# A change to a kernel

A Trainium2 kernel in raw Bass. Each change is traced through the code before it is run; then its result is given, and at the end why.

## The kernel

This version passes the check below. Parts that the changes do not touch are left out, as marked.

~~~python
from contextlib import ExitStack
import concourse.bass as bass
from concourse import mybir
F32 = mybir.dt.float32
BF16 = mybir.dt.bfloat16
I32 = mybir.dt.int32
ALU = mybir.AluOpType
ACT = mybir.ActivationFunctionType
AX = mybir.AxisListType
P = 128
EPS = 1e-5
NEG_BIG = -1.0e38
CH = 16
# ... lines 14 to 20 left out
BLK = 256
# ... lines 22 to 26 left out
    def __init__(self, x, src, gat_W, w1, w2):
        self.N, self.D = x.shape
        self.E = src.shape[0]
        self.H = gat_W.shape[1]
        self.HD = gat_W.shape[2]
        self.NT = -(-self.N // P)
        self.TAIL = self.N - (self.NT - 1) * P
        self.NX1, self.F1 = w1.shape[0], w1.shape[2]
        self.NX2, self.F2 = w2.shape[0], w2.shape[2]
        self.CAP = -(-5 * self.N // (4 * self.NX2))
        self.CT = -(-self.CAP // P)
        self.HW = self.HD + 1
        self.W = self.H * self.HW + 1
        self.G1 = (2 * self.N + self.NX1 * (TOK1 - 1)) // TOK1
        self.G2 = self.NX2 * -(-self.CAP // TOK2)
        self.ROWS = self.NT * P
        self.BLOCKS = -(-self.E // BLK)
        self.BG = -(-(self.BLOCKS + 1) // P)
        self.PARTS = -(-self.E // P)
        self.PG = -(-self.PARTS // P)
        self.BATCH = -(-(self.BLOCKS + self.NT) // STEPS)
        self.SG = -(-(self.BATCH * STEPS + STEPS) // P)
        self.SUPER = 2 * -(-(self.PARTS + self.N) // (2 * P))
        assert self.ROWS > self.N and self.PG * P <= self.BG * P * (BLK // P)
        assert self.NT == GROUP * GROUP
        self.G1 += self.G1 % 2
        self.G2 += self.G2 % 2
        assert self.D == 2 * P and self.NT % GROUP == 0
class Core:
    def __init__(self, nc, ctx):
        self.nc, self.ctx = nc, ctx
        self.used = []
    def sem(self, name):
        self.used.append(self.nc.alloc_semaphore(name))
        return self.used[-1]
# ... lines 62 to 65 left out
    def sems(self, name, n):
        return [self.sem(f"{name}_{j}") for j in range(n)]
    def sb(self, ctx, name, shape, dt=F32):
        return ctx.enter_context(self.nc.sbuf_tensor(name, shape, dt))
    def ps(self, ctx, name, shape, dt=F32):
        return ctx.enter_context(self.nc.psum_tensor(name, shape, dt))
    def dram(self, name, shape, dt=F32):
        return self.nc.dram_tensor(name, shape, dt, kind="Internal").ap()
class Chain:
    def __init__(self, eng, sem, start=0):
        self.eng, self.sem, self.n = eng, sem, start
    def mark(self, ins):
        ins.then_inc(self.sem, 1)
        self.n = self.n + 1
    def link(self, ins):
        self.mark(ins)
        self.eng.wait_ge(self.sem, self.n)
# ... lines 83 to 85 left out
    def __init__(self, nc, engine, row, depth, lag, top):
        self.nc, self.engine, self.row, self.depth, self.lag, self.top = nc, engine, row, depth, lag, top
        self.at = {}
# ... lines 89 to 97 left out
def staged(eng, steps, stages, depth, tables=()):
    def tick(i, j):
        for s, stage in stages:
            back, slot = (0, j - s) if j >= s else (1, j - s + depth)
            if not isinstance(i, int):
                stage(i - back, slot, i * depth + (j - s), False)
            elif 0 <= i * depth + j - s < steps:
                stage(i - back, slot, i * depth + j - s, i == back)
    def fetch(i):
        for table in tables:
            table.fetch(i)
    rounds = steps // depth
    for i in range(2):
        fetch(i)
        for j in range(depth):
            tick(i, j)
    with eng.Fori(2, rounds) as i:
        fetch(i)
        for j in range(depth):
            tick(i, j)
    if any(lag for lag, _ in stages):
        fetch(rounds)
    for j in range(max(lag for lag, _ in stages)):
        tick(rounds, j)
# ... lines 122 to 125 left out
def setup(k, S, ins, C):
    nc = k.nc
    ld = k.sem("weights_loaded")
# ... lines 129 to 131 left out
    with ExitStack() as ctx:
# ... lines 133 to 138 left out
        pt = k.ps(ctx, "wfb_ps", [P, 4, P])
        block = ctx.enter_context(nc.Block())
        def row(v):
# ... lines 142 to 198 left out
def project_nodes(k, S, C, tag, x_res, rhs, n_out, out_sb, xn_all=None, load_x=None, affine=None, zeroed=(), xn_rows=None):
# ... lines 200 to 206 left out
    tp = k.sem(f"{tag}_rows_transposed")
# ... lines 208 to 213 left out
    with ExitStack() as ctx:
# ... lines 215 to 220 left out
        xn = k.sb(ctx, f"{tag}_xn", [P, GROUP, S.D])
        xT = k.sb(ctx, f"{tag}_xT", [P, GROUP, 2, P])
        pt = k.ps(ctx, f"{tag}_pt", [P, 2, 512])
# ... lines 224 to 228 left out
        def _(sp):
            if load_x is not None:
                sp.wait_ge(xl, 1)
                full, tail = rows_of(load_x, S)
                for g in range(S.NT // GROUP):
                    hi = min((g + 1) * GROUP, S.NT - 1)
# ... lines 235 to 330 left out
                def transpose(j):
                    pe.wait_ge(ln, g * ops + (head + (j + 1) * per_row))
                    if j >= 2:
                        pe.wait_ge(tc, g * GROUP + (j - 1))
                    for c in range(2):
                        last = pe.transpose(pt[:, j % 2, c * P:(c + 1) * P], xn[:, j, c * P:(c + 1) * P],
                                            C.ident[:, :])
                    last.then_inc(tp, 1)
# ... lines 339 to 354 left out
def store_gat_tables(k, S, C, pr, T):
# ... lines 356 to 358 left out
    with ExitStack() as ctx:
        rest = k.sb(ctx, "terms_rest", [P, S.NT, S.H])
        block = ctx.enter_context(nc.Block())
        @block.sync
        def _(sp):
            sp.wait_ge(ca, 3)
            for i in range(S.NT // GROUP):
                a, b = i * GROUP, (i + 1) * GROUP
                sp.dma_start(T.h[a * P:b * P, :].rearrange("(i p) d -> p i d", p=P), pr[:, a:b, 0:S.W]).then_inc(st, 16)
# ... lines 368 to 379 left out
def edge_lists(k, S, ins, T):
    nc = k.nc
    BG = S.BG
    full = S.E // (BLK * P)
    rest = S.BLOCKS - 1 - full * P
    tail = S.E - (S.BLOCKS - 1) * BLK
    assert full == BG - 1 and 0 < rest < P - 1 and 0 < tail < BLK
    pd = k.sem("edge_pads_written")
    ld = k.sem("edge_lists_loaded")
    ch = k.sem("edge_lists_chain")
    st = k.sem("edge_lists_stored")
    with ExitStack() as ctx:
# ... lines 392 to 400 left out
        hi = k.sb(ctx, "src_hi", [P, BG * BLK], BF16)
        lo = k.sb(ctx, "src_lo", [P, BG * BLK], BF16)
        block = ctx.enter_context(nc.Block())
        src, dst = ins["src"], ins["dst"]
        at = full * P * BLK
# ... lines 406 to 409 left out
        def _(pool):
            pool.memset(si[:, full, :], FAR_SRC).then_inc(pd, 1)
            pool.memset(di[:, full, :], FAR_DST).then_inc(pd, 1)
            pool.memset(di[0:1, 0, 0:1], -1).then_inc(pd, 1)
# ... lines 414 to 427 left out
        def _(sp):
            sp.wait_ge(pd, 3)
            for out, data in loads:
                sp.dma_start(out, data, allow_slow_non_contiguous=True).then_inc(ld, 16)
# ... lines 432 to 441 left out
            for n, out, data in stores:
                sp.wait_ge(ch, n)
                sp.dma_start(out, data).then_inc(st, 16)
            sp.wait_ge(st, 16 * len(stores))
        @block.vector
        def _(dve):
# ... lines 448 to 450 left out
            dve.wait_ge(pd, 3)
            dve.wait_ge(ld, 16 * len(loads))
# ... lines 453 to 461 left out
            c.mark(dve.scalar_tensor_tensor(out=flat(low), in0=flat(hi_i), scalar=-float(P), in1=flat(si),
                                            op0=ALU.mult, op1=ALU.add))
            c.mark(dve.scalar_tensor_tensor(out=val[:, :, :], in0=di[:, :, own], scalar=float(S.NT), in1=hi_i[:, :, :],
# ... lines 465 to 515 stand in the diff
    zr = k.sem("zeros_written")
    ch = k.sem("tables_chain")
    io = k.sem("tables_iota")
    rr = k.sem("step_rows_counted")
    bp = k.sem("step_rows_spread")
    bs = k.sem("step_blocks_ready")
# ... lines 522 to 528 left out
    bi = k.sem("unit_parts_ready")
    ub = k.sem("unit_first_spread")
    ws = k.sem("step_windows_stored")
    sg = k.sems("step_rows_gathered", SG)
    sd = k.sem("step_rows_local")
    sv = k.sem("step_rows_stored")
# ... lines 535 to 545 stand in the diff
        e0 = k.sb(ctx, "block_first_window", [1, NB], I32)
        e1 = k.sb(ctx, "block_last_window", [1, NB], I32)
        gf = k.sb(ctx, "window_first", [1, NB])
        gl_f = k.sb(ctx, "window_last", [1, NB])
        row = k.sb(ctx, "step_count_rows", [1, 2, NB])
# ... lines 551 to 558 left out
        sb = k.sb(ctx, "step_block", [P, SG])
# ... lines 560 to 568 left out
        pc = k.sb(ctx, "part_units_summed", [P, PG])
        pl = k.sb(ctx, "part_places", [P, PG], I32)
# ... lines 571 to 602 stand in the diff
            pieces = []
            if lo:
                pieces.append((out[0:1, lo:PG], bass.AP(tensor=dst.tensor, offset=first + lo * P, ap=[[PG * P, 1], [P, PG - lo], [1, 1]])[:, :, 0]))
                pieces.append((out[1:rows, :], bass.AP(tensor=dst.tensor, offset=first + PG * P, ap=[[PG * P, rows - 1], [P, PG], [1, 1]])[:, :, 0]))
# ... lines 607 to 616 left out
        def _(sp):
            ends = dst[0:(NB - 1) * BLK].rearrange("(a b e) -> a b e", a=1, e=BLK)
            last = dst[(NB - 1) * BLK:S.E].rearrange("(a e) -> a e", a=1)
            sp.dma_start(d0[:, 0:NB - 1], ends[:, :, 0], allow_slow_non_contiguous=True).then_inc(ld, 16)
            sp.dma_start(d1[:, 0:NB - 1], ends[:, :, BLK - 1], allow_slow_non_contiguous=True).then_inc(ld, 16)
            sp.dma_start(d0[:, NB - 1:NB], last[:, 0:1]).then_inc(ld, 16)
            sp.dma_start(d1[:, NB - 1:NB], last[:, S.E - (NB - 1) * BLK - 1:]).then_inc(ld, 16)
            sp.wait_ge(pd, 1)
            for out, data in part_loads:
# ... lines 626 to 632 stand in the diff
            sp.wait_ge(us, 16 * PG)
            sp.dma_start(us_r[:, :, :], T.steps[0:NQ * P, :].rearrange("(s p) c -> p s c", p=P),
                         allow_slow_non_contiguous=True).then_inc(ur, 16)
            for j in range(SG):
# ... lines 637 to 643 left out
                                 allow_slow_non_contiguous=True).then_inc(sv, 16)
                sp.wait_ge(xc, j + 1)
# ... lines 646 to 658 stand in the diff
            pool.memset(pe_i[:, 1, :], 1).then_inc(io, 1)
            pool.memset(pe_i[:, 2, :], 0).then_inc(io, 1)
            pool.wait_ge(io, 3)
            pool.memset(pe_i[0:1, 2, 0:1], -1).then_inc(pd, 1)
# ... lines 663 to 665 left out
            for j in range(PG):
                pool.indirect_dma_start(
                    out=T.steps[:, :], out_offset=bass.IndirectOffsetOnAxis(ap=pl[:, j:j + 1], axis=0),
                    in_=pv[:, j, :], in_offset=None).then_inc(us, 16)
            pool.wait_ge(bs, 1)
            for j in range(SG):
# ... lines 672 to 684 stand in the diff
            dve.memset(zero[:, :], 0.0).then_inc(zr, 1)
            c.mark(dve.memset(zrow[:, :], 0.0))
            c.mark(dve.memset(row[:, :, :], 0.0))
# ... lines 688 to 692 left out
            dve.wait_ge(pd, 1)
# ... lines 694 to 699 left out
            dve.nop(nofuse=True).then_inc(ut, 1)
            dve.wait_ge(ld, 64)
# ... lines 702 to 711 left out
            dve.nop(nofuse=True).then_inc(rr, 1)
# ... lines 713 to 715 left out
            dve.nop(nofuse=True).then_inc(ui, 1)
# ... lines 717 to 726 left out
            c.link(dve.tensor_tensor(sw[:, :], kn[:, 0:SG], ss[:, :], ALU.subtract))
            c.link(dve.tensor_scalar(sw[:, :], sw[:, :], float(S.NT - 1), None, ALU.min))
# ... lines 729 to 742 stand in the diff
                                              pg[:, A_COL:A_COL + 2 * NQ].rearrange("p (s c) -> p c s", c=2)[:, a, :], 0.0,
# ... lines 744 to 761 stand in the diff
            c.link(dve.tensor_scalar(w_i[:, :], w_i[:, :], P.bit_length() - 1, None, ALU.arith_shift_right))
            c.mark(dve.tensor_copy(C.swin[:, :], w_i[0:1, :]))
# ... lines 764 to 767 left out
        def _(pe):
# ... lines 769 to 775 left out
            for j in range(SG):
                pe.wait_ge(sg[j], 16)
                if j >= 1:
                    pe.wait_ge(xc, j)
# ... lines 780 to 813 stand in the diff
    NB = S.BATCH
    RING = 4
    FEATS = W - 1
# ... lines 817 to 824 left out
    li = k.sems("gat_sources_loaded", RING)
    lg = k.sems("gat_flags_loaded", RING)
    lt = k.sems("gat_targets_loaded", 2)
    ga = k.sems("gat_rows_gathered", RING)
# ... lines 829 to 833 left out
    vr = k.sem("gat_dst_terms_read")
# ... lines 835 to 838 left out
    cs = k.sem("gat_tile_carries_ready")
# ... lines 840 to 850 left out
    with ExitStack() as ctx:
# ... lines 852 to 885 left out
        def until(eng, sem, value):
            if not isinstance(value, int) or value > 0:
                eng.wait_ge(sem, value)
# ... lines 889 to 902 left out
        def _(sp):
            sp.dma_start(tab[:, :], T.window.rearrange("(b k) -> b k", b=1)).then_inc(wt, 16)
            def turn(n):
                sp.wait_ge(ot, n + 1)
                sp.nop(nofuse=True)
                until(sp, oc, n)
                sp.nop(nofuse=True)
                sp.dma_start_transpose(ob[:, :, :], oT[:, :, :].rearrange("p t e -> p (t e)")).then_inc(tr, 16)
            def slot(n, i, a):
# ... lines 912 to 918 left out
                sp.dma_start(idx[:, b, :], T.idx[bass.ds(n, 1), :, :].rearrange("a p t -> p (a t)")).then_inc(li[b], 16)
# ... lines 920 to 925 left out
                sp.dma_start(lst[:, b, :, :], T.least[:, bass.ds(n * TILES, TILES)].partition_broadcast(H)).then_inc(lg[b], 16)
# ... lines 927 to 933 left out
        def _(pool):
            pool.iota(sel_i[:, :], pattern=[[H, TILES]], base=0, channel_multiplier=-1).then_inc(io, 1)
            def slot(n, i, a):
# ... lines 937 to 942 left out
                for t in range(TILES):
                    pool.indirect_dma_start(
                        out=g[:, b, t, :], out_offset=None, in_=T.h[:, :],
                        in_offset=bass.IndirectOffsetOnAxis(ap=idx[:, b, t:t + 1], axis=0)).then_inc(ga[b], 16)
            rounds(pool, slot, 0)
        @block.scalar
        def _(act):
# ... lines 950 to 970 left out
            def onehots(n, a):
                b = a % RING
                if a >= RING:
                    act.wait_ge(sc, n * STEPS - STEPS * (RING - 1))
                act.wait_ge(tr, n * 16 + 16)
                nc.scalar.copy(o[:, b, :, :], ob[:, :, :]).then_inc(oc, 1)
# ... lines 977 to 1117 left out
        def _(pe):
# ... lines 1119 to 1122 left out
            def factors(j, a):
# ... lines 1124 to 1127 left out
                first = o[0:1, a % RING, 0, :]
# ... lines 1129 to 1197 left out
def gat_finish(k, S, C, acc, x_res, x_dram):
    nc = k.nc
    NT, H, HD, HW, D = S.NT, S.H, S.HD, S.HW, S.D
    NG = NT // GROUP
# ... lines 1202 to 1211 left out
        last = NG - 1
# ... lines 1213 to 1251 left out
        for at in range(0, flat.shape[1], ZCOLS):
# ... lines 1253 to 1256 left out
def gnn_split(k, S, C, T, z, x_res, zb3):
    nc = k.nc
    NG, W = S.NT // GROUP, S.D
# ... lines 1260 to 1300 left out
            def rest(out, data, n, g):
                dve.wait_ge(pc, 3 * g + n)
                dve.tensor_tensor(out[:, :, 0:P], data[:, :, 0:P], zf3[:, g % 2, :, n - 1, :], ALU.subtract)
                return dve.tensor_tensor(out[:, :, P:2 * P], data[:, :, P:2 * P], zb3[:, at(g), n - 1, :], ALU.subtract)
# ... lines 1305 to 1334 left out
def gnn_dense(k, S, C, T, z, x_res, zb3, acc):
    nc = k.nc
    NT, NQ, NC = S.NT, S.SUPER, CHUNKS
# ... lines 1338 to 1342 left out
    HITS = 2
    PAIRS = CHUNK * DUO // HITS
# ... lines 1345 to 1361 left out
    with ExitStack() as ctx:
# ... lines 1363 to 1375 left out
        py = k.ps(ctx, "back_ps", [P, 512])
# ... lines 1377 to 1396 left out
            def load(q):
                if q >= SLOTS:
                    sp.wait_ge(oh, NC // DUO * (q - SLOTS + 1))
                sp.dma_start(ct[:, q % SLOTS, :, :].rearrange("p a u -> p (a u)"), T.codes[q, :, :])\
                  .then_inc(cl[q % SLOTS], 16)
            def turn(q):
                sp.wait_ge(ae, NC * (q + 1))
                if q:
                    sp.wait_ge(te, 16 * q)
                if q >= SLOTS:
                    sp.wait_ge(yf, PARTS * ((q - SLOTS) // 2 + 1))
                sp.dma_start_transpose(AV[:, q % SLOTS, :].rearrange("p (h n) -> p h n", h=NT),
                                       AT[:, q % 2, :, :].rearrange("p h v -> p (h v)")).then_inc(te, 16)
# ... lines 1410 to 1416 left out
        def _(pool):
            pool.iota(i2_i[:, :], pattern=[[1, 2 * P]], base=0, channel_multiplier=0).then_inc(io, 1)
            for s in range(NQ):
# ... lines 1420 to 1422 left out
                pool.indirect_dma_start(
                    out=zfv[:, s % SLOTS, :], out_offset=None, in_=T.zf3[:, :],
                    in_offset=bass.IndirectOffsetOnAxis(ap=C.vnode[:, s:s + 1], axis=0)).then_inc(zg[r % 2], 16)
        @block.vector
        def _(dve):
# ... lines 1428 to 1433 left out
            def onehots(q, r, k, c):
                n = c // DUO % SLOTS
                if c == 0:
                    dve.wait_ge(cl[k % SLOTS], r * 16 + 16)
                until(dve, bu, q * NC + (c + DUO - DUO * SLOTS))
                at = slice(CHUNK * c, CHUNK * (c + DUO))
                for out, w, a in ((ol, P, 1), (oj, NT, 0)):
                    shape = [P, PAIRS, w, HITS]
                    last = dve.tensor_tensor(out[:, n, :, :, :],
                                             ct[:, k % SLOTS, a, at].rearrange("p (u t) -> p u t", t=HITS).unsqueeze(2)
                                             .to_broadcast(shape),
                                             io_b[:, 0:w, :].unsqueeze(1).to_broadcast(shape), ALU.is_equal)
                last.then_inc(oh, 1)
# ... lines 1447 to 1466 left out
            def sums(q, k, c):
                if c == 1 and 2 <= k <= NQ + 1:
                    add_back(q, k)
                if c % 2 and c <= 2 * HALF - 1 and 3 <= k <= NQ + 2:
                    add_front(q, k, c)
                if c == 2 * HALF and 1 <= k <= NQ:
                    sum_back(q, k)
# ... lines 1474 to 1496 left out
        def _(pe):
# ... lines 1498 to 1525 left out
            def front(q, r, k, c):
# ... lines 1527 to 1529 left out
                chunk, first = front_at(k, c)
# ... lines 1531 to 1549 left out
def gnn_finish(k, S, C, T, z, acc, x_res):
    nc = k.nc
    NT = S.NT
    PER = 4
    parts = [(a, min(a + PER, NT)) for a in range(0, NT, PER)]
    xl = k.sems("residual_loaded", NT // GROUP)
    tp = k.sem("front_turned")
# ... lines 1557 to 1559 left out
    with ExitStack() as ctx:
        yfT = z[:, :, :].rearrange("p n d -> p (n d)")[:, NT * P:2 * NT * P]
        y = k.sb(ctx, "front_scaled_sb", [P, 2, PER, P])
        pt = k.ps(ctx, "front_turn_ps", [P, 2, PER, P])
# ... lines 1564 to 1579 left out
        def _(dve):
            for n, (a, b) in enumerate(parts):
                shape = [P, b - a, P]
# ... lines 1583 to 1602 left out
def route(k, S, C, tag, tok, logits, bias, choices, n_exp, capacity, src_of, dst_of, weight, gtab):
    nc = k.nc
    NT, X = S.NT, n_exp
    groups = S.G1 if capacity is None else S.G2
# ... lines 1607 to 1615 left out
    RING = 4
    with ExitStack() as ctx:
# ... lines 1618 to 1636 left out
        gc = k.sb(ctx, f"{tag}_gcmp", [P, groups, X])
        gw = k.sb(ctx, f"{tag}_gw", [P, groups])
        sl_i = k.sb(ctx, f"{tag}_slot_int", [P, NT], I32)
        hi = k.sb(ctx, f"{tag}_slot_tile", [P, choices, NT])
        lo = k.sb(ctx, f"{tag}_slot_lane", [P, choices, NT])
# ... lines 1642 to 1649 left out
        pt = k.ps(ctx, f"{tag}_total_ps", [P, 512])
# ... lines 1651 to 1657 left out
        def _(dve):
# ... lines 1659 to 1670 left out
            if choices == 2:
# ... lines 1672 to 1678 left out
                dve.nop(nofuse=True).then_inc(ex, 1)
# ... lines 1680 to 1684 left out
            else:
                c.link(tt(pv[:, :, :], lg[:, :, :], wide(mx[:, 0, :]), ALU.subtract))
                dve.nop(nofuse=True).then_inc(ex, 1)
# ... lines 1688 to 1696 left out
            dve.nop(nofuse=True).then_inc(mr, 1)
# ... lines 1698 to 1747 left out
            dve.wait_ge(ou, choices * NT)
# ... lines 1749 to 1766 left out
        def _(pe):
# ... lines 1768 to 1770 left out
            pe.matmul(pt[:, 0:NT * X], C.ones[:, :], flat, start=True, stop=True).then_inc(rk, 1)
            for m in range(choices * NT):
# ... lines 1773 to 1779 stand in the diff
    D = S.D
    wl = k.sems(f"{tag}_weights_loaded", 2)
    xl = k.sems(f"{tag}_rows_loaded", 2)
    tp = k.sem(f"{tag}_rows_turned")
# ... lines 1784 to 1788 left out
    ys = k.sems(f"{tag}_out_stored", 2)
    with ExitStack() as ctx:
# ... lines 1791 to 1795 left out
        xT = k.sb(ctx, f"{tag}_rows_T", [P, 2, 2, tok])
        hT = k.sb(ctx, f"{tag}_hidden", [P, FC, tok])
        yo = k.sb(ctx, f"{tag}_out_rows", [P, 2, Q, D])
# ... lines 1799 to 1804 stand in the diff
            def load(i, b, t, first):
                e = expert_of(sp, t)
                if not first:
                    sp.wait_ge(yc, (t - 1) * Q)
                    sp.nop(nofuse=True)
                sp.dma_start(w1s[:, b, :, :], w1[bass.ds(e, 1), :, :].rearrange("a (c p) f -> p (a c) f", p=P)).then_inc(wl[b], 16)
# ... lines 1811 to 1817 stand in the diff
                if t >= 2:
                    pool.wait_ge(tp, 2 * (t - 1))
                for q in range(Q):
                    pool.indirect_dma_start(
                        out=xr[:, t % 2, q, :], out_offset=None, in_=xn[:, :],
                        in_offset=bass.IndirectOffsetOnAxis(ap=src_of[:, t * Q + q:t * Q + q + 1], axis=0)).then_inc(xl[t % 2], 16)
            def put(t):
                pool.wait_ge(yc, (t + 1) * Q)
                for q in range(Q):
                    pool.indirect_dma_start(
                        out=y[:, :], out_offset=bass.IndirectOffsetOnAxis(ap=dst_of[:, t * Q + q:t * Q + q + 1], axis=0),
                        in_=yo[:, t % 2, q, :], in_offset=None).then_inc(ys[t % 2], 16)
# ... lines 1830 to 1835 stand in the diff
                pool.wait_ge(ys[b], 16 * Q * (groups // 2))
        @block.tensor
        def _(pe):
            def turn(i, b, t, first):
                pe.wait_ge(xl[b], i * (16 * Q) + 16 * Q)
                if not (first and b == 0):
                    pe.wait_ge(tc, t * 2)
                for c in range(2):
                    for q in range(Q):
                        last = pe.transpose(px[:, c, q * P:(q + 1) * P], xr[:, b, q, c * P:(c + 1) * P], C.ident[:, :])
                    last.then_inc(tp, 1)
            def hidden(i, b, t, first):
# ... lines 1848 to 1856 left out
            def outs(i, b, t, first):
                pe.wait_ge(hc, t * FC + FC)
                for q in range(Q):
                    if not (first and b == 0 and q < 2):
                        pe.wait_ge(yc, t * Q + (q - 1))
                    for f in range(FC):
# ... lines 1863 to 1869 stand in the diff
                for f in range(FC):
                    act.wait_ge(hp, t * FC + (f + 1))
# ... lines 1872 to 1878 stand in the diff
                for c in range(2):
                    dve.wait_ge(tp, t * 2 + (c + 1))
                    if not first:
                        dve.wait_ge(hp, (t - 1) * FC)
                    dve.tensor_copy(xT[:, b, c, :], px[:, c, 0:tok]).then_inc(tc, 1)
            def outs(i, b, t, first):
                if not first:
                    dve.wait_ge(ys[b], i * (16 * Q))
# ... lines 1887 to 1893 stand in the diff
    parts = NT // GROUP
    gt = k.sems(f"{tag}_rows_taken", parts)
# ... lines 1896 to 1899 left out
    with ExitStack() as ctx:
# ... lines 1901 to 1906 left out
        def load(eng):
            for g in range(parts):
                for n in range(choices):
                    own = rows[n * S.ROWS:(n + 1) * S.ROWS, :].rearrange("(i p) d -> p i d", p=P)
                    at = slice(g * GROUP, (g + 1) * GROUP)
                    eng.dma_start(y[:, n, at, :], own[:, at, :]).then_inc(gt[g], 16)
        @block.vector
        def _(dve):
            c = Chain(dve, ch)
            shape = [P, GROUP, D]
            if guard:
                c.link(dve.memset(lim[:, :], 0.0))
            for g in range(parts):
                at = slice(g * GROUP, (g + 1) * GROUP)
                for n in range(choices):
                    dve.wait_ge(wd, g * choices + n + 1)
# ... lines 1923 to 1929 left out
                    ins = dve.tensor_tensor(x_res[:, at, :], x_res[:, at, :], v, ALU.add)
                    if n == choices - 1:
                        ins.then_inc(dn, 1)
# ... lines 1933 to 1935 left out
        def _(act):
            for g in range(parts):
                act.wait_ge(gt[g], 16 * choices)
# ... lines 1939 to 1966 left out
def gnn_moe_kernel(nc, ins, out):
    S = Shapes(ins["x"], ins["src"], ins["L0_gnn_W"], ins["L0_ffn_W1"], ins["L1_ffn_w1"])
    NT, D, H = S.NT, S.D, S.H
    with ExitStack() as top:
        k = Core(nc, top)
        C, T = Namespace(), Namespace()
        C.ident = k.sb(top, "ident", [P, P])
        C.ones = k.sb(top, "ones", [P, P])
        C.iota = k.sb(top, "iota", [P, P])
        C.upper = k.sb(top, "upper", [P, P])
        C.lower = k.sb(top, "lower", [P, P])
        C.wiota = k.sb(top, "wiota", [P, NT])
        C.eps = k.sb(top, "eps", [P, 1])
        C.one = k.sb(top, "one", [P, 1])
        C.waug = k.sb(top, "w_aug", [P, 2, D + 2 * H])
        C.wfb = k.sb(top, "w_fb", [P, 2, D])
        C.wr = k.sb(top, "w_router", [P, 2, S.NX1])
        C.wg = k.sb(top, "w_gate", [P, 2, S.NX2])
        C.br = k.sb(top, "b_router", [P, S.NX1])
        C.bg = k.sb(top, "b_gate", [P, S.NX2])
        C.gat_bias = k.sb(top, "gat_bias", [P, D])
        C.gnn_bias = k.sb(top, "gnn_bias", [P, D])
        C.gamma = k.sb(top, "gamma", [P, D])
        C.beta = k.sb(top, "beta", [P, D])
        C.in_deg = k.sb(top, "in_deg", [P, NT])
        C.out_deg = k.sb(top, "out_deg", [P, NT])
# ... lines 1993 to 1998 stand in the diff
        T.zf3 = k.dram("zf_piece_rows", [NT * P, 3 * P], BF16)
        T.gnn = k.dram("gnn_part_rows", [S.BG * P * SUB, 2 * P])
        T.gat = k.dram("gat_block_rows", [S.BG * P, 4 * BLK])
        T.idx = k.dram("gat_batch_sources", [S.SG * P // STEPS, P, TILES], I32)
        T.local = k.dram("gat_step_targets", [S.SG * P, BLK], BF16)
        T.flags = k.dram("gat_tile_flags", [S.SG * P * SUB, 2 * P])
        T.least = k.dram("gat_tile_least", [2, S.SG * P * SUB])
        T.window = k.dram("gat_step_windows", [S.SG * P], I32)
        T.hi = k.dram("source_his", [P, S.BG * BLK], BF16)
        T.lo = k.dram("source_los", [P, S.BG * BLK], BF16)
        T.steps = k.dram("unit_steps", [(S.SUPER + 1) * P, 2])
        T.codes = k.dram("unit_codes", [S.SUPER, P, 2 * P], BF16)
        T.xn = k.dram("normal_rows", [S.ROWS, D])
        T.y1 = k.dram("moe1_rows_out", [2 * S.ROWS + S.G1 * TOK1, D])
        T.y2 = k.dram("moe2_rows_out", [S.ROWS + S.G2 * TOK2, D])
# ... lines 2014 to 2020 left out
        with ExitStack() as gat:
            C.adst = k.sb(gat, "a_dst_pieces", [P, NT, 3 * H], BF16)
            with ExitStack() as ctx:
                x0 = k.sb(ctx, "x_in", [P, NT, D])
                pr = k.sb(ctx, "gat_products", [P, NT, D + 2 * H])
                project_nodes(k, S, C, "gat", x0, C.waug, D + 2 * H, pr, load_x=ins["x"], zeroed=[T.y1[0:2 * S.ROWS, :], T.y2[0:S.ROWS, :]])
                store_gat_tables(k, S, C, pr, T)
# ... lines 2028 to 2034 stand in the diff
                weight = k.sb(ctx, f"{tag}_weight", [P, choices, NT])
                gtab = k.sb(ctx, f"{tag}_group_expert", [1, groups], I32)
                with ExitStack() as inner:
                    xn = k.sb(inner, f"{tag}_xn_all", [P, NT, D])
                    logits = k.sb(inner, f"{tag}_raw_logits", [P, NT, X])
                    project_nodes(k, S, C, tag, x_res, rhs, X, logits, xn_all=xn, affine=affine, xn_rows=T.xn)
                    route(k, S, C, tag, tok, logits, bias, choices, X, capacity, src_of, dst_of, weight, gtab)
                per = groups // X
                if capacity is None:
                    def expert_of(eng, t):
                        return eng.value_load(gtab[0:1, bass.ds(t, 1)], min_val=0, max_val=X - 1)
                else:
# ... lines 2047 to 2056 stand in the diff
            project_nodes(k, S, C, "gnn", x_res, C.wfb, D, z)
            gnn_split(k, S, C, T, z, x_res, zb3)
            acc = k.sb(ctx, "back_acc", [P, NT + 1, P])
            gnn_dense(k, S, C, T, z, x_res, zb3, acc)
# ... lines 2061 to 2067 stand in the diff
        "L1_ffn_b2"]
def kernel(**inputs):
    import numpy as np
# ... lines 2071 to 2073 left out
    arrays, ins = {}, {}
    for name in _INS:
        a = np.ascontiguousarray(inputs[name])
        arrays["in_" + name] = a
        ins[name] = nc.dram_tensor("in_" + name, a.shape, mybir.dt.from_np(a.dtype), kind="ExternalInput").ap()
    shape = inputs["x"].shape
# ... lines 2080 to 2083 left out
~~~

## The check

Each version is built for the chip and then run in the instruction-level simulator with its race detector on. The run must end, and the outputs must be finite and agree with the reference within bounds. A version can fail by a data race, a semaphore race, a deadlock, NaN or inf, wrong values, a read of memory that it has not written, or a refusal by the build. The simulator fills memory that was never written with NaN and refuses most reads of bytes that still belong to an earlier tile. The race detector takes semaphore waits and drains, with what follows from them, as order. Queue order serves between TensorE's matmuls and transposes, except in the row-tile case below; on another engine it does not order a compute instruction's write after an earlier compute instruction's read, whatever the distance. It also counts as data races, when nothing orders them, two engines on one PSUM bank and 32-partition quadrant, reads included; two matmuls from different row tiles of one tiling mode into one bank and quadrant; and two Pool instructions in which different Q7 cores both read or both write the same 16 partitions, the cores being counted from each operand's start partition. A wait on an engine's compute instruction covers its earlier compute instructions. Most reads of SBUF or PSUM bytes last written under another tensor's name are refused, padding included.

## Change 1, to the kernel above

~~~diff
--- before.py
+++ after.py
@@ -465,51 +465,119 @@
                                             op0=ALU.mult, op1=ALU.add))
             dve.tensor_scalar(flat(fs), flat(fs), NEG_BIG, None, ALU.mult)
             c.mark(dve.tensor_scalar(flat(fe), flat(fe), NEG_BIG, None, ALU.mult))
-class SourceCount:
-    def __init__(self, k, S, C, T, ctx, out):
-        self.S, self.C, self.T, self.out = S, C, T, out
+class DenseTables:
+    def __init__(self, k, S, C, T, ctx):
+        self.nc, self.S, self.C, self.T = k.nc, S, C, T
         self.steps = S.BG * BLK // CH
+        self.extra = 3
+        assert self.steps == 2 * S.G1 and S.SUPER == S.G1 + 2 * self.extra
         self.ld = k.sem("count_lists_loaded")
         self.tb = k.sem("count_table_ready")
         self.co = k.sem("count_onehots_ready")
         self.cu = k.sem("count_onehots_used")
+        self.rg = k.sems("part_rows_gathered", 2)
+        self.cr = k.sem("codes_local")
+        self.tp = k.sem("codes_turned")
+        self.tc = k.sem("codes_copied")
+        self.cs = k.sems("codes_stored", 2)
         self.hi = k.sb(ctx, "count_hi", [P, S.BG * BLK], BF16)
         self.lo = k.sb(ctx, "count_lo", [P, S.BG * BLK], BF16)
         self.io = k.sb(ctx, "count_iota", [P, P, 2], BF16)
         self.ohl = k.sb(ctx, "count_onehot_lo", [P, 2, CH // 2, P, 2], BF16)
         self.ohh = k.sb(ctx, "count_onehot_hi", [P, 2, CH // 2, S.NT, 2], BF16)
-    def load(self, eng):
-        eng.dma_start(self.hi[:, :], self.T.hi[:, :]).then_inc(self.ld, 16)
-        eng.dma_start(self.lo[:, :], self.T.lo[:, :]).then_inc(self.ld, 16)
+        self.vr = k.sb(ctx, "part_rows", [P, 2, 2, P])
+        self.row = k.sb(ctx, "codes_out", [P, 2, 2 * P], BF16)
+        self.pd = k.ps(ctx, "source_counts_ps", [P, 512])
+        self.pt = k.ps(ctx, "codes_ps", [P, 512])
+    def codes_of(self, i, b, t):
+        if isinstance(t, int):
+            return [(n, n % 2, n // 2) for n in (range(3 * t, 3 * t + 3) if t < self.extra else [t + 2 * self.extra])]
+        return [(t + 2 * self.extra, b, i + self.extra)]
+    def load(self, sp):
+        sp.dma_start(self.hi[:, :], self.T.hi[:, :]).then_inc(self.ld, 16)
+        sp.dma_start(self.lo[:, :], self.T.lo[:, :]).then_inc(self.ld, 16)
+    def store(self, sp):
+        def stage(i, b, t, first):
+            for n, m, r in self.codes_of(i, b, t):
+                sp.wait_ge(self.tc, n + 1)
+                sp.nop(nofuse=True)
+                sp.dma_start(self.T.codes[bass.ds(n, 1), :, :].rearrange("a p c -> p (a c)"), self.row[:, m, :])\
+                  .then_inc(self.cs[m], 16)
+        return stage
+    def stored(self, sp):
+        for m in range(2):
+            sp.wait_ge(self.cs[m], 16 * (self.S.SUPER // 2))
+    def gather(self, pool, t):
+        for n, m, r in self.codes_of(0, 0, t):
+            if n >= 2:
+                pool.wait_ge(self.tp, n - 1)
+            pool.indirect_dma_start(
+                out=self.vr[:, m, :, :].rearrange("p a e -> p (a e)"), out_offset=None, in_=self.T.gnn[:, :],
+                in_offset=bass.IndirectOffsetOnAxis(ap=self.C.vpart[:, n:n + 1], axis=0)).then_inc(self.rg[m], 16)
     def table(self, dve):
         dve.tensor_copy(self.io[:, :, :], self.C.iota[:, :].unsqueeze(2).to_broadcast([P, P, 2])).then_inc(self.tb, 1)
         dve.wait_ge(self.tb, 1)
         dve.wait_ge(self.ld, 32)
-    def onehots(self, dve, t):
-        if t >= 2:
-            dve.wait_ge(self.cu, t - 1)
-        at = slice(t * CH, (t + 1) * CH)
+    def onehots(self, dve, n, j):
+        if not isinstance(n, int) or n >= 2:
+            dve.wait_ge(self.cu, n - 1)
         for out, data, w in ((self.ohl, self.lo, P), (self.ohh, self.hi, self.S.NT)):
             shape = [P, CH // 2, w, 2]
-            last = dve.tensor_tensor(out[:, t % 2, :, :, :],
-                                     data[:, at].rearrange("p (u t) -> p u t", t=2).unsqueeze(2).to_broadcast(shape),
+            last = dve.tensor_tensor(out[:, j, :, :, :],
+                                     data[:, bass.ds(n * CH, CH)].rearrange("p (u t) -> p u t", t=2).unsqueeze(2).to_broadcast(shape),
                                      self.io[:, 0:w, :].unsqueeze(1).to_broadcast(shape), ALU.is_equal)
         last.then_inc(self.co, 1)
-    def sums(self, pe, pd, t):
-        pe.wait_ge(self.co, t + 1)
-        for j in range(CH):
-            last = pe.matmul(pd, self.ohl[:, t % 2, j // 2, :, j % 2], self.ohh[:, t % 2, j // 2, :, j % 2],
-                             start=t == 0 and j == 0, stop=t == self.steps - 1 and j == CH - 1)
+    def compare(self, dve):
+        def stage(i, b, t, first):
+            if not isinstance(t, int) or t >= 1:
+                for j in range(2):
+                    self.onehots(dve, t * 2 + (j - 2), j)
+            for n, m, r in self.codes_of(i, b, t):
+                dve.wait_ge(self.rg[m], r * 16 + 16)
+                dve.tensor_scalar(self.vr[:, m, 0, :], self.vr[:, m, 0, :], self.C.vcode[:, bass.ds(n, 1)], None,
+                                  ALU.subtract).then_inc(self.cr, 1)
+        return stage
+    def sums(self, pe, n, j):
+        pe.wait_ge(self.co, n + 1)
+        for c in range(CH):
+            last = pe.matmul(self.pd[:, 0:self.S.NT], self.ohl[:, j, c // 2, :, c % 2], self.ohh[:, j, c // 2, :, c % 2],
+                             start=isinstance(n, int) and n == 0 and c == 0,
+                             stop=isinstance(n, int) and n == self.steps - 1 and c == CH - 1)
         last.then_inc(self.cu, 1)
-    def keep(self, dve, pd):
+    def turn(self, pe):
+        def stage(i, b, t, first):
+            if not isinstance(t, int) or t >= 1:
+                for j in range(2):
+                    self.sums(pe, t * 2 + (j - 2), j)
+            for n, m, r in self.codes_of(i, b, t):
+                pe.wait_ge(self.cr, n + 1)
+                if not isinstance(n, int) or n >= 1:
+                    pe.wait_ge(self.tc, n)
+                for a in range(2):
+                    last = pe.transpose(self.pt[:, a * P:(a + 1) * P], self.vr[:, m, a, :], self.C.ident[:, :])
+                last.then_inc(self.tp, 1)
+        return stage
+    def copy(self, act):
+        def stage(i, b, t, first):
+            for n, m, r in self.codes_of(i, b, t):
+                act.wait_ge(self.tp, n + 1)
+                if not isinstance(n, int) or n >= 2:
+                    act.wait_ge(self.cs[m], r * 16)
+                self.nc.scalar.copy(self.row[:, m, :], self.pt[:, 0:2 * P]).then_inc(self.tc, 1)
+        return stage
+    def rest(self, dve, pe):
+        for eng, step in ((dve, self.onehots), (pe, self.sums)):
+            if eng is not None:
+                for j in range(2):
+                    step(eng, self.steps - 2 + j, j)
+    def keep(self, dve):
         dve.wait_ge(self.cu, self.steps)
-        return dve.tensor_scalar(self.out[:, :], pd, 1.0, None, ALU.add)
+        dve.tensor_scalar(self.C.in_deg[:, :], self.pd[:, 0:self.S.NT], 1.0, None, ALU.add)
 def edge_tables(k, S, C, ins, T):
     nc = k.nc
     NB, NQ, SG = S.BLOCKS, S.SUPER, S.SG
     PB, PG, W = S.PARTS, S.PG, S.NT
     GS = P // STEPS
-    RING = 16
     ld = k.sem("block_ends_loaded")
     ul = k.sem("part_ends_loaded")
     pd = k.sem("part_pads_written")
@@ -535,11 +603,6 @@
     xp = k.sem("step_sources_turned")
     xc = k.sem("step_sources_copied")
     xs = k.sem("step_sources_stored")
-    rg = k.sems("part_rows_gathered", RING)
-    cr = k.sem("codes_local")
-    tp = k.sem("codes_turned")
-    tc = k.sem("codes_copied")
-    cs = k.sem("codes_stored")
     with ExitStack() as ctx:
         d0 = k.sb(ctx, "block_first", [1, NB], I32)
         d1 = k.sb(ctx, "block_last", [1, NB], I32)
@@ -571,32 +634,21 @@
         us_r = k.sb(ctx, "unit_steps_rows", [P, NQ, 2])
         uf = k.sb(ctx, "unit_column_sums", [P, 2, NQ + 1])
         ug = k.sb(ctx, "unit_sums", [P, 2, NQ])
-        bk_i = k.sb(ctx, "unit_part_int", [P, NQ], I32)
-        gc = k.sb(ctx, "unit_node_code", [P, NQ])
         w_i = k.sb(ctx, "super_window_int", [P, NQ], I32)
         w_f = k.sb(ctx, "super_window_f", [P, NQ])
         sr = k.sb(ctx, "step_rows", [P, SG, 4, SUB, P])
         sl = k.sb(ctx, "step_local", [P, SG, BLK], BF16)
         lm = k.sb(ctx, "step_least", [P, SG, 2, SUB])
         sx = k.sb(ctx, "step_sources", [P, SG, P, SUB], I32)
-        vr = k.sb(ctx, "part_rows", [P, RING, 2, P])
-        co = k.sb(ctx, "codes_out", [P, NQ, 2 * P], BF16)
-        count = SourceCount(k, S, C, T, ctx, C.in_deg)
         pw = k.ps(ctx, "step_rows_ps", [P, 4, 512])
         pg = k.ps(ctx, "unit_sums_ps", [P, 512])
         px = k.ps(ctx, "step_sources_ps", [P, SUB, P])
-        pt = k.ps(ctx, "codes_ps", [P, 2, 512])
         block = ctx.enter_context(nc.Block())
         dst = ins["dst"]
         half = -(-NB // 2)
         cuts = [(a, min(a + half, NB)) for a in (0, half)]
         A_OFF, A_SUM, A_COL, A_WIN = 0, 8, 8 + 2 * NQ, 8 + 4 * NQ
         assert A_WIN + NQ <= 512
-        early = 2 * SG
-        late = count.steps - early
-        def counted(m):
-            return range(2 * m, 2 * m + 2) if m < SG else \
-                range(early + (m - SG) * late // NQ, early + (m - SG + 1) * late // NQ)
         def ends_of(first, n, out):
             rows, rest = n // PG, n % PG
             lo = -(-max(-first, 0) // P)
@@ -626,7 +678,6 @@
                 sp.dma_start(out, data, allow_slow_non_contiguous=True).then_inc(ul, 16)
             sp.wait_ge(zr, 1)
             sp.dma_start(T.steps.rearrange("(p f) c -> p (f c)", p=P), zero[:, :]).then_inc(zd, 16)
-            count.load(sp)
             sp.wait_ge(bs, 1)
             sp.dma_start(T.window.rearrange("(j p) -> p j", p=P), sw_i[:, :],
                          allow_slow_non_contiguous=True).then_inc(ws, 16)
@@ -646,13 +697,9 @@
                 for m in range(GS):
                     sp.dma_start(T.idx[j * GS + m, :, :],
                                  sx[:, j, m * STEPS:(m + 1) * STEPS, :].rearrange("p k t -> p (k t)")).then_inc(xs, 16)
-            for s in range(NQ):
-                sp.wait_ge(tc, s + 1)
-                sp.dma_start(T.codes[s, :, :], co[:, s, :]).then_inc(cs, 16)
             sp.wait_ge(ws, 16)
             sp.wait_ge(sv, 16 * 5 * SG)
             sp.wait_ge(xs, 16 * GS * SG)
-            sp.wait_ge(cs, 16 * NQ)
         @block.gpsimd
         def _(pool):
             pool.memset(pe_i[:, 0, :], -5).then_inc(io, 1)
@@ -672,13 +719,6 @@
                 pool.indirect_dma_start(
                     out=sr[:, j, :, :, :].rearrange("p a t e -> p (a t e)"), out_offset=None, in_=T.gat[:, :],
                     in_offset=bass.IndirectOffsetOnAxis(ap=sb_i[:, j:j + 1], axis=0)).then_inc(sg[j], 16)
-            pool.wait_ge(bi, 1)
-            for s in range(NQ):
-                if s >= RING:
-                    pool.wait_ge(tp, s - RING + 1)
-                pool.indirect_dma_start(
-                    out=vr[:, s % RING, :, :].rearrange("p a e -> p (a e)"), out_offset=None, in_=T.gnn[:, :],
-                    in_offset=bass.IndirectOffsetOnAxis(ap=bk_i[:, s:s + 1], axis=0)).then_inc(rg[s % RING], 16)
         @block.vector
         def _(dve):
             c = Chain(dve, ch)
@@ -729,14 +769,11 @@
             c.mark(dve.tensor_copy(sw_i[:, :], sw[:, :]))
             c.link(dve.tensor_scalar(s0[:, :], sw[:, :], float(P), None, ALU.mult))
             dve.nop(nofuse=True).then_inc(bs, 1)
-            count.table(dve)
             for j in range(SG):
                 dve.wait_ge(sg[j], 16)
                 c.mark(dve.tensor_reduce(lm[:, j, :, :], sr[:, j, 2:4, :, :], AX.X, ALU.min))
                 dve.tensor_scalar(sl[:, j, :], sr[:, j, 1, :, :].rearrange("p t e -> p (t e)"), s0[:, j:j + 1], None,
                                   ALU.subtract).then_inc(sd, 1)
-                for t in counted(j):
-                    count.onehots(dve, t)
             dve.wait_ge(uc, 1)
             for a in range(2):
                 c.link(dve.tensor_tensor_scan(uf[:, a, 1:NQ + 1], zero[:, 0:NQ],
@@ -744,18 +781,11 @@
                                               ALU.add, ALU.add))
             c.link(dve.tensor_tensor(ug[:, :, :], pg[:, A_SUM:A_SUM + 2 * NQ].rearrange("p (s c) -> p c s", c=2),
                                      uf[:, :, 0:NQ], ALU.add))
-            c.link(dve.tensor_scalar(bk_i[:, :], ug[:, 0, :], 1.0, None, ALU.subtract))
+            c.mark(dve.tensor_scalar(C.vpart[:, :], ug[:, 0, :], 1.0, None, ALU.subtract))
             c.link(dve.tensor_tensor(ug[:, 1, :], kn[:, :], ug[:, 1, :], ALU.subtract))
             c.link(dve.tensor_scalar(ug[:, 1, :], ug[:, 1, :], float(S.ROWS - 1), None, ALU.min))
-            c.link(dve.tensor_scalar(gc[:, :], ug[:, 1, :], float(W), None, ALU.mult))
+            c.link(dve.tensor_scalar(C.vcode[:, :], ug[:, 1, :], float(W), None, ALU.mult))
             dve.nop(nofuse=True).then_inc(bi, 1)
-            for s in range(NQ):
-                dve.wait_ge(rg[s % RING], 16 * (s // RING + 1))
-                dve.tensor_scalar(vr[:, s % RING, 0, :], vr[:, s % RING, 0, :], gc[:, s:s + 1], None,
-                                  ALU.subtract).then_inc(cr, 1)
-                for t in counted(SG + s):
-                    count.onehots(dve, t)
-            c.mark(count.keep(dve, pw[:, 0, 0:S.NT]))
             dve.wait_ge(ub, 1)
             c.mark(dve.tensor_copy(C.vnode[:, :], ug[:, 1, :]))
             c.link(dve.tensor_copy(w_i[:, :], pg[:, A_WIN:A_WIN + NQ]))
@@ -780,34 +810,19 @@
                 for t in range(SUB):
                     last = pe.transpose(px[:, t, :], sr[:, j, 0, t, :], C.ident[:, :])
                 last.then_inc(xp, 1)
-                if j == 0:
-                    pe.wait_ge(bs, 1)
-                for t in counted(j):
-                    count.sums(pe, pw[:, 0, 0:S.NT], t)
             pe.wait_ge(ur, 16)
             steps = us_r[:, :, :].rearrange("p s c -> p (s c)")
             pe.wait_ge(ui, 1)
             pe.matmul(pg[:, A_SUM:A_SUM + 2 * NQ], C.upper[:, :], steps, start=True, stop=False)
             pe.matmul(pg[:, A_SUM:A_SUM + 2 * NQ], C.ident[:, :], steps, start=False, stop=True)
             pe.matmul(pg[:, A_COL:A_COL + 2 * NQ], C.ones[:, :], steps, start=True, stop=True).then_inc(uc, 1)
-            for s in range(NQ):
-                pe.wait_ge(cr, s + 1)
-                if s >= 2:
-                    pe.wait_ge(tc, s - 1)
-                for a in range(2):
-                    last = pe.transpose(pt[:, s % 2, a * P:(a + 1) * P], vr[:, s % RING, a, :], C.ident[:, :])
-                last.then_inc(tp, 1)
-                for t in counted(SG + s):
-                    count.sums(pe, pw[:, 0, 0:S.NT], t)
+            pe.wait_ge(bi, 1)
             pe.matmul(pg[:, A_WIN:A_WIN + NQ], C.ones[0:1, :], ug[0:1, 1, :], start=True, stop=True).then_inc(ub, 1)
         @block.scalar
         def _(act):
             for j in range(SG):
                 act.wait_ge(xp, j + 1)
                 nc.scalar.copy(sx[:, j, :, :].rearrange("p k t -> p t k"), px[:, :, :]).then_inc(xc, 1)
-            for s in range(NQ):
-                act.wait_ge(tp, s + 1)
-                nc.scalar.copy(co[:, s, :], pt[:, s % 2, 0:2 * P]).then_inc(tc, 1)
 def gat_edges(k, S, C, T, acc):
     nc = k.nc
     H, HD, HW, W, NT = S.H, S.HD, S.HW, S.W, S.NT
@@ -1773,7 +1788,7 @@
                 pe.wait_ge(oh, m + 1)
                 pe.matmul(pi[:, :], ol[:, m % RING, :], ot[:, m % RING, :], start=m == 0,
                           stop=m == choices * NT - 1).then_inc(ou, 1)
-def experts(k, S, C, tag, tok, groups, F, func, xn, y, src_of, dst_of, w1, b1, w2, b2, expert_of):
+def experts(k, S, C, tag, tok, groups, F, func, xn, y, src_of, dst_of, w1, b1, w2, b2, expert_of, tables):
     nc = k.nc
     FC = F // P
     Q = tok // P
@@ -1799,6 +1814,7 @@
         px = k.ps(ctx, f"{tag}_turn_ps", [P, 2, 512])
         ph = k.ps(ctx, f"{tag}_hidden_ps", [P, 2, 512])
         py = k.ps(ctx, f"{tag}_out_ps", [P, 2, 512])
+        side = DenseTables(k, S, C, tables, ctx) if tables is not None else None
         block = ctx.enter_context(nc.Block())
         @block.sync
         def _(sp):
@@ -1811,7 +1827,12 @@
                 sp.dma_start(b1s[:, b, :], b1[bass.ds(e, 1), :].rearrange("a (p c) -> p (a c)", p=P)).then_inc(wl[b], 16)
                 sp.dma_start(w2s[:, b, :, :], w2[bass.ds(e, 1), :, :].rearrange("a (p c) d -> p (a c) d", p=P)).then_inc(wl[b], 16)
                 sp.dma_start(b2s[:, b, :], b2[bass.ds(e, 1), :].rearrange("a d -> (a d)").partition_broadcast(P)).then_inc(wl[b], 16)
-            staged(sp, groups, [(0, load)], 2)
+            if side is None:
+                staged(sp, groups, [(0, load)], 2)
+            else:
+                side.load(sp)
+                staged(sp, groups, [(0, load), (2, side.store(sp))], 2)
+                side.stored(sp)
         @block.gpsimd
         def _(pool):
             def take(t):
@@ -1830,6 +1851,8 @@
             for t in range(groups + 2):
                 if t < groups:
                     take(t)
+                if side is not None and t < groups:
+                    side.gather(pool, t)
                 if t >= 2:
                     put(t - 2)
             for b in range(2):
@@ -1863,7 +1886,11 @@
                         last = pe.matmul(py[:, q % 2, 0:D], hT[:, f, q * P:(q + 1) * P], w2s[:, b, f, :],
                                          start=f == 0, stop=f == FC - 1)
                     last.then_inc(yp, 1)
-            staged(pe, groups, [(1, hidden), (0, turn), (1, outs)], 2)
+            if side is None:
+                staged(pe, groups, [(1, hidden), (0, turn), (1, outs)], 2)
+            else:
+                staged(pe, groups, [(1, hidden), (0, turn), (1, outs), (1, side.turn(pe))], 2)
+                side.rest(None, pe)
         @block.scalar
         def _(act):
             def hidden(i, b, t, first):
@@ -1872,7 +1899,10 @@
                     if f == 0 and not (first and b == 0):
                         act.wait_ge(yp, t * Q)
                     nc.scalar.activation(hT[:, f, :], ph[:, f % 2, 0:tok], func, bias=b1s[:, b, f:f + 1]).then_inc(hc, 1)
-            staged(act, groups, [(0, hidden)], 2)
+            if side is None:
+                staged(act, groups, [(0, hidden)], 2)
+            else:
+                staged(act, groups, [(1, side.copy(act)), (0, hidden)], 2)
         @block.vector
         def _(dve):
             def turned(i, b, t, first):
@@ -1887,7 +1917,13 @@
                 for q in range(Q):
                     dve.wait_ge(yp, t * Q + (q + 1))
                     dve.tensor_tensor(yo[:, b, q, :], py[:, q % 2, 0:D], b2s[:, b, :], ALU.add).then_inc(yc, 1)
-            staged(dve, groups, [(0, turned), (1, outs)], 2)
+            if side is None:
+                staged(dve, groups, [(0, turned), (1, outs)], 2)
+            else:
+                side.table(dve)
+                staged(dve, groups, [(0, turned), (1, outs), (0, side.compare(dve))], 2)
+                side.rest(dve, None)
+                side.keep(dve)
 def combine(k, S, tag, choices, weight, rows, x_res, guard, out):
     nc = k.nc
     NT, D = S.NT, S.D
@@ -1993,6 +2029,8 @@
         C.dinv = k.sb(top, "inv_root_degrees", [P, 2, NT])
         C.vnode = k.sb(top, "vrow_nodes", [P, S.SUPER], I32)
         C.vlocal = k.sb(top, "vrow_local", [P, S.SUPER])
+        C.vpart = k.sb(top, "vrow_part", [P, S.SUPER], I32)
+        C.vcode = k.sb(top, "vrow_node_code", [P, S.SUPER])
         C.swin = k.sb(top, "super_window", [1, S.SUPER], I32)
         T.h = k.dram("h_rows", [NT * P, S.W])
         T.x = k.dram("residual_rows", [NT * P, D])
@@ -2028,7 +2066,7 @@
             gat_edges(k, S, C, T, acc)
         gat_finish(k, S, C, acc, x_res, ins["x"])
         k.recycle()
-        def moe(tag, tok, rhs, bias, choices, X, capacity, affine, groups, F, func, y, w, guard, store):
+        def moe(tag, tok, rhs, bias, choices, X, capacity, affine, groups, F, func, y, w, guard, store, tables):
             with ExitStack() as ctx:
                 src_of = k.sb(ctx, f"{tag}_slot_source", [P, groups * tok // P], I32)
                 dst_of = k.sb(ctx, f"{tag}_slot_target", [P, groups * tok // P], I32)
@@ -2047,10 +2085,10 @@
                     def expert_of(eng, t):
                         assert per == 2
                         return t // 2
-                experts(k, S, C, tag, tok, groups, F, func, T.xn, y, src_of, dst_of, *w, expert_of)
+                experts(k, S, C, tag, tok, groups, F, func, T.xn, y, src_of, dst_of, *w, expert_of, tables)
                 combine(k, S, tag, choices, weight, y, x_res, guard, store)
         moe("moe1", TOK1, C.wr, C.br, 2, S.NX1, None, (C.gamma, C.beta), S.G1, S.F1, ACT.Gelu, T.y1,
-            (ins["L0_ffn_W1"], ins["L0_ffn_b1"], ins["L0_ffn_W2"], ins["L0_ffn_b2"]), False, None)
+            (ins["L0_ffn_W1"], ins["L0_ffn_b1"], ins["L0_ffn_W2"], ins["L0_ffn_b2"]), False, None, T)
         with ExitStack() as ctx:
             z = k.sb(ctx, "gnn_z", [P, NT, D])
             zb3 = k.sb(ctx, "zb_pieces", [P, NT, 3, P], BF16)
@@ -2061,7 +2099,7 @@
             gnn_finish(k, S, C, T, z, acc, x_res)
         k.recycle()
         moe("moe2", TOK2, C.wg, C.bg, 1, S.NX2, S.CAP, None, S.G2, S.F2, ACT.Relu, T.y2,
-            (ins["L1_ffn_w1"], ins["L1_ffn_b1"], ins["L1_ffn_w2"], ins["L1_ffn_b2"]), True, out)
+            (ins["L1_ffn_w1"], ins["L1_ffn_b1"], ins["L1_ffn_w2"], ins["L1_ffn_b2"]), True, out, None)
 _INS = ["x", "src", "dst", "L0_gnn_W", "L0_gnn_att_src", "L0_gnn_att_dst", "L0_gnn_bias", "L0_ffn_gamma",
         "L0_ffn_beta", "L0_ffn_Wr", "L0_ffn_br", "L0_ffn_W1", "L0_ffn_b1", "L0_ffn_W2", "L0_ffn_b2", "L1_gnn_W_f",
         "L1_gnn_W_b", "L1_gnn_bias_param", "L1_ffn_gate_w", "L1_ffn_gate_b", "L1_ffn_w1", "L1_ffn_b1", "L1_ffn_w2",
~~~

### Trace

1. The diff in order.
 - `SourceCount` becomes `DenseTables`: new semaphores `rg`, `cr`, `tp`, `tc`, `cs`; buffers `vr` (two slots), `row` (two slots); PSUM `pd`, `pt`; stages for store, gather, compare, turn and copy.
 - `edge_tables` loses `RING`, the code semaphores, `bk_i`, `gc`, `vr`, `co`, `pt`, the counting calls, and the per-unit loops on SP, Pool, DVE, PE and ACT.
 - It writes `C.vpart` and `C.vcode`, and PE gains `pe.wait_ge(bi, 1)`.
 - `experts` gets `tables`, builds `side`, and adds stages on all five engines.
 - The top level gets `C.vpart`, `C.vcode`; moe1 passes `T`, moe2 passes `None`.

2. `edge_tables`, DVE tail. `c.mark(... C.vpart ...)` is followed by `c.link`s that wait on the same chain count, so it has completed before `bi`. `C.vcode` is linked itself. Both are full-width writes under their own names, and the later readers sit in another block.

3. `edge_tables`, PE tail. The `A_WIN` matmul writes the bank of `pg` that DVE reads at `A_SUM` and `A_COL`. Previously the `cr` waits kept PE behind DVE; now `pe.wait_ge(bi, 1)` does, and `bi` comes after linked reads and after the final `ug[:, 1, :]` write. DVE's next read of `pg` waits on `ub`. The removed `pe.wait_ge(bs, 1)` guarded the counts in `pw`, which are also gone. This part closes.

4. PSUM in `experts`. `px`, `ph`, `py` are `[P, 2, 512]` fp32, two banks each, six in all. `pd` and `pt` are one 2 KiB bank each. Eight banks of eight: it fits, provided nothing else is live; the `inner` scope with `project_nodes` and `route` has closed. The SBUF total cannot be formed, as shapes are left out. The asserts on `steps` and `SUPER` depend on unseen sizes too.

5. `codes_of`. With an int `t` of 0, 1, 2 it gives n = 0..2, 3..5, 6..8, and t = 3 gives n = 9. With a register `t` it gives only `t + 6`. Slots are `n % 2`, rounds `n // 2`. For lag 1 the first loop trip is i = 2, j = 0: t = 3, slot 1, i - back = 1, so n = 9, m = 1, r = 4 = 9 // 2. That agrees.

6. Pool at trip t = 0. The loop does `take(0)`, then `side.gather(pool, 0)`. n = 0 and n = 1 issue at once into slots 0 and 1. For n = 2, `if n >= 2: pool.wait_ge(self.tp, n - 1)` asks for tp >= 1. Pool goes no further, and `take(1)` lies behind this wait.

7. Who raises `tp`? Only `last.then_inc(self.tp, 1)` in `side.turn`, on PE. The PE list is `[(1, hidden), (0, turn), (1, outs), (1, side.turn(pe))]`.
 - tick(0, 0): lag-1 stages have index -1 and are skipped; `turn` runs t = 0 on `xl[0]`, which `take(0)` supplied.
 - tick(0, 1): `hidden` t = 0, then `turn` t = 1, then `outs` t = 0, and last `side.turn` t = 0.

8. Can PE pass `turn` t = 1? It starts with `pe.wait_ge(xl[b], i * (16 * Q) + 16 * Q)`, b = 1, i = 0: xl[1] >= 16·Q. The increments of `xl[1]` come from the gathers in `take`, `.then_inc(xl[t % 2], 16)`, with t = 1 the first odd trip. That trip is behind step 6's wait. So Pool waits for PE's first unit turn, while PE waits for Pool's second row gather.

9. Could some other route raise tp or xl[1]? `side.turn` is called nowhere else, and the names are separate: `{tag}_rows_turned` is the expert's own `tp`, while `codes_turned` is `self.tp`. `xl` is also the expert's, and `load` on SP increments `wl` only. DVE raises `cr` to 2 after n = 0 and 1, then waits for `rg[0]` at 32 for n = 2, which Pool has not issued. ACT's first `side.copy` waits tp >= 1. Nothing breaks the cycle, and it does not depend on the timing of a DMA.

10. The store at lag 2, independently. `staged` runs two static rounds: at i = 1, j = 0 and 1 give t = 0 and 1, so n = 0..5. The first loop trip, i = 2, j = 0, has t = i*2 - 2 = 2 as a register, so `codes_of` gives n = 8 alone, m = 0, r = 1 + 3 = 4. Units 6 and 7 are never stored.

11. The effect on `cs`. ACT's copy at lag 1 handles t = 2 statically (i = 1, j = 1): n = 6, 7, 8. For n = 8 it waits `cs[0]` >= 64, four stores; only units 0, 2 and 4 reach that slot, 48. The next store to the slot is n = 8, which waits tc >= 9, and tc is 8. This is a second cycle, hit later. `stored` would also fall short by 16 on each semaphore.

12. Remaining places. `onehots` at n >= 2 waits `cu` >= n - 1 before rewriting slot j, and `n % 2 == j` throughout. The `pt` bank is handed PE to ACT by `tp` and back by `tc` >= n. `rest` runs steps - 2 and steps - 1, which is t = G1 continued. moe2 receives `None` and keeps the old lists. The `nop` before the stores on SP follows the waits and does no harm. These close.

13. Weighing. The cycle of steps 6 to 8 stands in the first static trips, holds on every schedule, and precedes any wrong value. Step 11 adds another of the same kind. No unordered access was found before that point. The forecast is a hang in moe1's expert block, Pool waiting on `codes_turned` and PE on `xl[1]`.

Verdict before the run: it deadlocks (chance of passing: 3 in 100).

### Result

The version deadlocked.

~~~text
DeadlockException: Deadlock detected!
simulate(): machine quiescent with 19 timeline(s) still parked — deadlock:
  core 0 I-6029: parked on SemWait { wait: SyncWait { sync_type: semaphore, id: 125, ant_name: Some("moe1_out_ready"), wait_mode: sem_ge_imm, wait_value: Some(2), wait_reg: None }, receive_overhead_ns: 0 }
  core 0 I-6214: parked on SemWait { wait: SyncWait { sync_type: semaphore, id: 135, ant_name: Some("codes_turned"), wait_mode: sem_ge_imm, wait_value: Some(1), wait_reg: None }, receive_overhead_ns: 8 }
  core 0 I-7250: parked on SemWait { wait: SyncWait { sync_type: semaphore, id: 119, ant_name: Some("moe1_rows_loaded_1"), wait_mode: sem_ge_imm, wait_value: Some(32), wait_reg: None }, receive_overhead_ns: 12 }
  core 0 I-7742: parked on SemWait { wait: SyncWait { sync_type: semaphore, id: 135, ant_name: Some("codes_turned"), wait_mode: sem_ge_imm, wait_value: Some(1), wait_reg: None }, receive_overhead_ns: 8 }
  core 0 I-7881: parked on SemWait { wait: SyncWait { sync_type: semaphore, id: 132, ant_name: Some("part_rows_gathered_0"), wait_mode: sem_ge_imm, wait_value: Some(32), wait_reg: None }, receive_overhead_ns: 7 }
[cut]
~~~

## Trying a fix

Steps 6 to 8 found it: Pool is parked at `codes_turned` 1, PE at `moe1_rows_loaded_1` 32, and DVE's `part_rows_gathered_0` 32 follows; the message is cut. Gathers must come behind the next `take`. Steps 10 and 11's skipped stores need lag 1, whose first register trip is 3.

~~~diff
--- before.py
+++ after.py
@@ -1832,5 +1832,5 @@
             else:
                 side.load(sp)
-                staged(sp, groups, [(0, load), (2, side.store(sp))], 2)
+                staged(sp, groups, [(0, load), (1, side.store(sp))], 2)
                 side.stored(sp)
         @block.gpsimd
@@ -1852,6 +1852,6 @@
                 if t < groups:
                     take(t)
-                if side is not None and t < groups:
-                    side.gather(pool, t)
+                if side is not None and 1 <= t <= groups:
+                    side.gather(pool, t - 1)
                 if t >= 2:
                     put(t - 2)
~~~

With `take(1)` issued first, PE passes `turn` 1 and `outs` 0 and raises `codes_turned`; the later triple trips close in the same way. At lag 1 the stores cover 0 to 8 statically, then 9 onward, giving SUPER / 2 per semaphore. A store now precedes the next weight load, but its copy needs only weights already loaded. The remaining risk is a fault later than the hang, which the hang would have hidden. Chance of passing: 83 in 100.

The patched version passed the check.

The run confirms that the two hunks together clear the hang and give right values; neither was tested alone, and the patched version was not run on a chip. The patch cures both cycles. In "need lag 1", "need" is too strong: another cure that gives units 6 and 7 their stores before unit 8's would do. "Gathers must come behind the next `take`" is too strong as well: gathers 0 and 1 wait for nothing, and with `side.turn` placed before `turn` in PE's list, `codes_turned` would rise without `take(1)`. It gives up some slack: gathers are issued one `take` later, and SP awaits each copy a trip sooner, before the next weight load.

## Why change 1 failed

The deciding rule comes from the code: each engine's stream blocks at its wait, so a wait must not stand before the instruction that its own increment depends on. The Trainium skill's page on debugging hangs names unsatisfiable semaphore waits as a cause, so a chip would hang too. The earlier kernel kept the code gathers in `edge_tables`, sixteen slots deep, apart from `take`.

The trace in hindsight. Steps 6 to 8 decided it, with step 9 predicting the parked `rg[0]` wait. The second cycle of steps 10 and 11 was never reached in a run, since the first stops the kernel earlier; it rests on the count alone, and the patched version does not have it. Step 4's open SBUF total and the unseen asserts are settled by the build reaching the simulator. The declaration of `yc` stands in left-out lines, so that `moe1_out_ready` is its name is likely, not shown.

To carry over. When side work is inserted into an engine's software-pipelined loop, check whether a wait in it depends on another engine getting past something that the first engine issues only later. Where a static prologue handles several items per trip, count for each stage lag which items fall between the static trips and the loop.
